# A change to a kernel

A Trainium2 kernel in raw Bass. Each change is traced through the code before it is run; then its result is given, and at the end why.

## The inputs

From the reference program:

~~~python
kernel_name = 'mk_audio_tower_d2_tok_audfeat1024_r4_10583d'
~~~

The reference program's inputs, by name, type and shape:

~~~text
x: float32 [64, 64, 256]
L0_tok_W1: float32 [1024, 256]
L0_tok_b1: float32 [256]
L0_tok_W2: float32 [256, 256]
L0_tok_b2: float32 [256]
L0_attn_w_q: float32 [256, 256]
L0_attn_w_k: float32 [256, 256]
L0_attn_w_v: float32 [256, 256]
L0_attn_w_o: float32 [256, 256]
L0_ffn_w_gate: float32 [256, 8]
L0_ffn_w_expert: float32 [256, 256]
L0_ffn_b_expert: float32 [256]
L1_attn_phazor_real: float32 [256]
L1_attn_phazor_imag: float32 [256]
L1_attn_phazor_init_real: float32 [256]
L1_attn_phazor_init_imag: float32 [256]
L1_attn_last_conv_real: float32 [256]
L1_attn_last_conv_imag: float32 [256]
L1_ffn_Wg: float32 [256, 8]
L1_ffn_W1: float32 [8, 256, 512]
L1_ffn_W2: float32 [8, 256, 512]
L1_ffn_W3: float32 [8, 512, 256]
~~~

## The kernel

This version passes the check below. Parts that the changes do not touch are left out, as marked.

~~~python
from contextlib import ExitStack
import concourse.bass as bass
from concourse import mybir
F32 = mybir.dt.float32
BF16 = mybir.dt.bfloat16
I32 = mybir.dt.int32
ALU = mybir.AluOpType
ACT = mybir.ActivationFunctionType
AX = mybir.AxisListType.X
def audio_tower_kernel(
    nc, x, W1, b1, W2, b2, w_q, w_k, w_v, w_o, w_gate, w_expert, b_expert,
    ph_re, ph_im, pi_re, pi_im, lc_re, lc_im, Wg, M1, M2, M3, out,
):
    P = 128
    B, V, T_IN = x.shape
    DM = W1.shape[1]
# ... lines 17 to 22 left out
    STEPS = TILES // TS
# ... lines 24 to 52 left out
    with ExitStack() as ctx:
# ... lines 54 to 63 left out
        ident_b = sb("ident_b", [P, P], BF16)
# ... lines 65 to 82 left out
        bias3 = sb("bias3", [P, 2, DM], BF16)
# ... lines 84 to 155 left out
        def stats(n):
            return {k: sb(f"{k}_{n}", s) for k, s in dict(
# ... lines 158 to 190 left out
        psum = ctx.enter_context(nc.psum_tensor("psum", [P, 8, 512], F32))
        bank = [psum[:, i, :] for i in range(8)]
# ... lines 193 to 207 left out
        v_tile, v_dst, v_ssm_added = (sem(n) for n in "v_tile v_dst v_ssm_added".split())
        v_chain, v_ask, v_batch_in, v_xq_rows, v_batch_att, v_oq_rows = (
            sem(n) for n in "v_chain v_ask v_batch_in v_xq_rows v_batch_att v_oq_rows".split())
        v_att_added, v_norm2, v_scales, v_qk, v_less_max, v_probsT = (
            sem(n) for n in "v_att_added v_norm2 v_scales v_qk v_less_max v_probsT".split())
# ... lines 213 to 218 left out
        v_kept, v_ffn_added, v_ranked = (sem(n) for n in "v_kept v_ffn_added v_ranked".split())
# ... lines 220 to 225 left out
        p_norm2T, p_expert, p_places, p_places2, p_norm3T, p_ssm_rows = (
            sem(n) for n in "p_norm2T p_expert p_places p_places2 p_norm3T p_ssm_rows".split())
# ... lines 228 to 257 left out
        def _(sp):
# ... lines 259 to 302 left out
            for i in range(STEPS):
                sp.wait_ge(a_norm4, TS * (i + 1))
                sp.dma_start(xs_tiles[:, TS * i:TS * (i + 1), :], X4[i]).then_inc(d_xs[i], 16)
                sp.wait_ge(v_ssm_added, i + 1)
# ... lines 307 to 313 left out
        def _(pool):
# ... lines 315 to 317 left out
            for t, v in ((ident_b, 0.0), (ident, 0.0), (tri_b, 1.0), (batch_mean, 1.0 / L), (ones_e, 1.0),
# ... lines 319 to 325 left out
            for t in (ident_b, ident):
# ... lines 327 to 466 left out
        def _(act):
# ... lines 468 to 748 left out
        def _(dve):
# ... lines 750 to 785 left out
            ln(v.tensor_scalar(bias3[:], hi, ident[:, 0:1], None, ALU.mult))
            own()
            ln(v.tensor_tensor(bias_rest, bias_rest, mid, ALU.subtract))
            ln(v.scalar_tensor_tensor(bias3[:], mid, ident[:, 1:2], bias3[:], ALU.mult, ALU.add))
            own()
            v.scalar_tensor_tensor(bias3[:], bias_rest, ident[:, 2:3], bias3[:], ALU.mult, ALU.add).then_inc(v_biases, 1)
# ... lines 792 to 1018 left out
            def ssm_added(i, S, rows):
# ... lines 1020 to 1025 left out
                r.then_inc(v_ssm_added, 1)
                dve.wait_ge(v_ssm_added, i + 1)
# ... lines 1028 to 1065 left out
            def att_added(i):
# ... lines 1067 to 1074 left out
                r.then_inc(v_att_added, 1)
                norm_stats(SD, lambda t_: H[:, TS * i + t_, :], added + [(v_att_added, i + 1)])
# ... lines 1077 to 1561 left out
        def _(pe):
            mm = nc.tensor.matmul
            tr = nc.tensor.transpose
            def layer1(i, c, lo=0, hi=STRIDE):
# ... lines 1566 to 1571 left out
                for n, r in list(enumerate(order))[lo:hi]:
# ... lines 1573 to 1579 left out
                    last = mm(bank[6 + c], W1s[:, r, P * c:P * (c + 1)],
# ... lines 1581 to 1584 left out
            def layer2(i):
# ... lines 1586 to 1589 left out
                for t in range(TS):
                    z = bank[6 + t // 2][:, DM * (t % 2):DM * (t % 2 + 1)]
                    for c in range(CH):
                        mm(z, h1T[:, c, P * t:P * (t + 1)], W2s[:, c, :], start=(c == 0), stop=False)
                    mm(z, ones_b[:], bias3[:, 0, :], start=False, stop=True).then_inc(p_layer2, 1)
            def scores(i, slot, batches):
# ... lines 1596 to 1598 left out
                for b in batches:
                    wait(pe, v_less_max, BT * i + b - 1)
                    for n in range(DBLK):
                        for t in range(TS):
                            last = mm(bank[b % 2][32 * t:32 * t + 32, 64 * n:64 * n + 64],
# ... lines 1604 to 1606 left out
            def values(i, slot, batches):
# ... lines 1608 to 1615 left out
                for h in range(NH):
                    w = TS * VW
                    for b in batches:
                        last = mm(bank[2 + h // 4][32 * b:32 * b + 32, w * (h % 4):w * (h % 4 + 1)],
# ... lines 1620 to 1640 left out
            def logits(i, z):
                pe.wait_ge(a_norm4T, i + 1)
                for t in range(TS):
                    for c in range(CH):
                        last = mm(z[:, E * t:E * (t + 1)], x4T[i][:, c, P * t:P * (t + 1)],
                                  Wgs[:, c, :], start=(c == 0), stop=(c == CH - 1))
                last.then_inc(p_logits, 1)
            def places0(i, to):
# ... lines 1649 to 1652 left out
                mm(z, tri_b[:], mk[:, here:here + TS, :], start=True, stop=False)
                for n in range(here):
                    mm(z, ones_b[:], mk[:, n:n + 1, :].to_broadcast([P, TS, E]), start=False, stop=False)
                for t in range(TS - 1):
                    last = mm(z[:, t + 1:TS, :], ones_b[:], mk[:, here + t:here + t + 1, :].to_broadcast([P, TS - 1 - t, E]),
                              start=False, stop=(t == TS - 2))
                last.then_inc(p_places, 1)
            def att_mean(i):
                pe.wait_ge(v_batch_att, i + 1)
                mm(bank[3][:, 0:2 * TS], batch_mean[:], SD["bs"][:].rearrange("p a t -> p (a t)"),
                   start=True, stop=True).then_inc(p_batch_att, 1)
            def att_columns(i):
                pe.wait_ge(v_oq_rows, i + 1)
                for c in range(CH):
                    for t in range(TS):
                        last = tr(bank[3].bitcast(BF16)[:, SN * c + P * t:SN * c + P * (t + 1)],
                                  oq[:, t, P * c:P * (c + 1)], ident_b[:])
                last.then_inc(p_oqT, 1)
            def att_proj(i):
                pe.wait_ge(a_oqT, i + 1)
                for t in range(TS):
                    for c in range(CH):
                        last = mm(bank[6 + t // 2][:, DM * (t % 2):DM * (t % 2 + 1)], oqT[:, c, P * t:P * (t + 1)],
# ... lines 1676 to 1685 left out
            def expert_rows(i, tiles=range(TS)):
                pe.wait_ge(a_norm2T, i + 1)
                pe.wait_ge(v_att_added, i + 1)
                for t in tiles:
                    wait(pe, a_expert, TS * i + t - 1)
                    z = bank[6 + t % 2]
                    mm(z[:, 0:DE], xT[:, 0, P * t:P * (t + 1)], WE[:, 0, :], start=True, stop=False)
                    mm(z[:, 0:DM], ones_b[:], bias3[:, 1, :], start=False, stop=False)
                    mm(z[:, 0:DE], xT[:, 1, P * t:P * (t + 1)], WE[:, 1, :], start=False, stop=True
                       ).then_inc(p_expert, 1)
            def batch_mean_in(i, slot):
                pe.wait_ge(v_batch_in, i + 1)
                wait(pe, v_att_rows, done(slot - 1, C_LAG))
                mm(bank[2][:, 0:TS], batch_mean[:], SB1["bs"][:, 0, :], start=True, stop=True).then_inc(p_batch_in, 1)
            def in_columns(i):
# ... lines 1701 to 1703 left out
                for c in range(CH):
                    for t in range(TS):
                        last = tr(bank[4].bitcast(BF16)[:, SN * c + P * t:SN * c + P * (t + 1)],
                                  xq[:, t, P * c:P * (c + 1)], ident_b[:])
                last.then_inc(p_xqT, 1)
            def qkv(i, slot):
# ... lines 1710 to 1715 left out
                for t in range(TS):
                    wait(pe, a_qkv, TS * i + t - 1)
                    for c in range(CH):
                        mm(bank[(3, 5)[t % 2]], xqT[:, c, P * t:P * (t + 1)],
                           WT[:, c, 0:2, :].rearrange("p w d -> p (w d)"), start=(c == 0), stop=(c == CH - 1))
                    for c in range(CH):
                        last = mm(bank[(2, 4)[t % 2]][:, 0:DM], xqT[:, c, P * t:P * (t + 1)],
# ... lines 1723 to 1727 left out
            mm(bank[2][:, 0:4], ones[:], wsum[:], start=True, stop=True).then_inc(p_abs_sum, 1)
# ... lines 1729 to 1731 left out
            for c in range(CH):
                for w in range(4):
                    for o in range(CH):
                        last = tr(bank[4 + c].bitcast(BF16)[:, DM * w + P * o:DM * w + P * (o + 1)],
                                  wter[:, w, o, P * c:P * (c + 1)], ident_b[:])
# ... lines 1737 to 1769 left out
            att_columns(0)
            layer1(3, 1, 7)
            in_columns(2)
            pe.wait_ge(a_hidden, CH * STEPS)
            att_proj(0)
            values(1, 3, range(0, 2))
            pe.wait_ge(v_att_added, 1)
            layer2(3)
            values(1, 3, range(2, BT))
            qkv(2, 3)
            wait(pe, v_less_max, BT * done(3, C_LAG))
            norm2_columns(0)
            pe.wait_ge(a_qkv, TS * 3)
            att_mean(1)
            pe.wait_ge(d_we, 48)
            pe.wait_ge(a_embed, STEPS)
            expert_rows(0)
            for slot in range(STEPS, SLOTS_OF_STEPS):
                iA, iB, iC, iD, iN, iS = (step_of(slot, lag) for lag in LAGS)
                if iN is not None and not (iN <= 1):
                    places0(iN, bank[6])
                if iB is not None:
                    batch_mean_in(iB, slot)
                if iN is not None and (iN <= 1):
                    places0(iN, bank[6])
                if iC is not None:
                    scores(iC, slot, range(0, 2))
                    scores(iC, slot, range(2, BT))
                if iD is not None:
                    att_columns(iD)
                if iB is not None:
                    in_columns(iB)
                if iD is not None:
                    wait(pe, a_expert, TS * done(slot - 1, D_LAG))
                    wait(pe, v_kept, done(slot, N_LAG))
                    att_proj(iD)
                if iB is not None:
                    qkv(iB, slot)
                if iC is not None:
                    values(iC, slot, range(0, 2))
                if iN is not None:
                    wait(pe, v_less_max, BT * done(slot, C_LAG))
                    wait(pe, a_norm2T, done(slot - 1, D_LAG))
                    norm3_columns(iN, bank[0:2])
                if iC is not None:
                    values(iC, slot, range(2, BT))
                if iD is not None:
                    wait(pe, v_less_max, BT * done(slot, C_LAG))
                    wait(pe, a_norm3T, done(slot, N_LAG))
                    norm2_columns(iD)
                    expert_rows(iD, range(0, 1))
                    if iC == 2:
                        pe.wait_ge(v_att_rows, 3)
                        att_mean(2)
                    expert_rows(iD, range(1, TS))
            def places2(n, lo, hi, counted, z):
                pe.wait_ge(v_mask2, n + 1)
                w = hi - lo + counted
                zt = z[:, 0:w * E].rearrange("p (t e) -> p t e", e=E)
                mm(zt, tri_b[:], mask2[:, lo:lo + w, :], start=True, stop=False)
                for t in range(lo + w - 1):
                    here = max(t + 1, lo)
                    last = mm(zt[:, here - lo:w, :], ones_b[:], mask2[:, t:t + 1, :].to_broadcast([P, lo + w - here, E]),
                              start=False, stop=(t == lo + w - 2))
                last.then_inc(p_places2, 1)
            def slot_tables(n, tiles, width, z):
                pe.wait_ge(a_part, n + 1)
                pe.wait_ge(v_tile, n + 1)
                for t in range(tiles):
                    pe.wait_ge(v_row, t // TS + 1)
                    for k in range(2):
                        last = mm(z[:, 0:2 * width], in_row[t // TS][:, k, t % TS, :],
                                  tables[n][:, k, t].rearrange("p w a -> p (w a)"),
                                  start=(t == 0 and k == 0), stop=(t == tiles - 1 and k == 1))
                last.then_inc(p_table, 1)
            def gate_columns(n, tiles, width, z):
                pe.wait_ge(v_gate_table, n + 1)
                for t in range(tiles):
                    for k in range(2):
                        last = mm(z[:, 0:3 * width], in_row[t // TS][:, k, t % TS, :],
# ... lines 1850 to 1876 stand in the diff
            pe.wait_ge(a_norm2T, STEPS)
            pe.wait_ge(a_norm3T, 3)
            pe.wait_ge(v_slot_expert, 1)
            pe.wait_ge(d_moe, 32)
            pe.wait_ge(d_m3, 16)
            slot_in = (d_fetch0, d_fetch1)
            def slot_rows(j, u, loads):
                pe.wait_ge(slot_in[u], loads)
                if isinstance(j, int) and j == 0:
                    pe.wait_ge(a_norm4T, 2)
                else:
                    pe.wait_ge(a_slotT, j)
                for c in range(CH):
                    last = tr(bank[0][:, P * c:P * (c + 1)], xrow[:, u, P * c:P * (c + 1)], ident[:])
                last.then_inc(p_slotT, 1)
            def slot_up(j, u):
                e = pe.value_load(exi[0:1, bass.ds(j, 1)], min_val=0, max_val=E - 1)
                pe.wait_ge(a_slotT, j + 1)
                for w, z, signal in ((M1s, bank[2], p_up_h), (M2s, bank[3], p_up_g)):
                    for c in range(CH):
                        last = mm(z, xrT[:, u, c, :], w[:, bass.ds(e, 1), c, :].rearrange("p a h -> p (a h)"),
                                  start=(c == 0), stop=(c == CH - 1))
                    last.then_inc(signal, 1)
            def slot_act(j, u):
                pe.wait_ge(v_gated, j + 1)
                if isinstance(j, int) and j == 10:
                    pe.wait_ge(v_gate_slot, 2)
                for c in range(HC):
                    last = tr(bank[4 + u][:, P * c:P * (c + 1)], sil[:, u, P * c:P * (c + 1)], ident[:])
                last.then_inc(p_actT, 1)
            def slot_down(j, u):
                e = pe.value_load(exi[0:1, bass.ds(j, 1)], min_val=0, max_val=E - 1)
                pe.wait_ge(a_actT, j + 1)
                if not (isinstance(j, int) and j < 1):
                    pe.wait_ge(a_slot_out, j)
                for c in range(HC):
                    last = mm(bank[6][:, 0:DM], actT[:, u, c, :],
                              M3s[:, bass.ds(e, 1), c, :].rearrange("p a d -> p (a d)"),
                              start=(c == 0), stop=(c == HC - 1))
                last.then_inc(p_down, 1)
            late = (bank[1], bank[7])
            def behind_act(j):
                if j == 3:
                    logits(2, bank[7])
                if j == 4:
                    places2(1, EARLY, FIRST, 1, bank[7])
                if j == 9:
                    gate_columns(1, FIRST, MORE, bank[4])
                if j == 11:
                    logits(3, bank[7])
                if j == 12:
                    places2(2, FIRST, TILES, 1, bank[1])
            def behind_up(j):
                if j == 0:
                    pe.wait_ge(v_gate_slot, 1)
                    pe.wait_ge(a_expert, TS * STEPS)
                    state_rows(2, late)
                if j == 1:
                    pe.wait_ge(v_ssm_added, 3)
                    places0(3, bank[1])
                if j == 2:
                    pe.wait_ge(v_kept, 4)
                    norm4_columns(2, late)
                if j == 4:
                    pe.wait_ge(v_ranked, 1)
                    norm3_columns(3, late)
                if j == 5:
                    pe.wait_ge(a_norm3T, STEPS)
                    slot_tables(1, FIRST, MORE, bank[7])
                if j == 8:
                    pe.wait_ge(v_src, 2)
                    state_rows(3, late)
                if j == 10:
                    pe.wait_ge(v_ssm_added, STEPS)
                    norm4_columns(3, late)
                if j == 15:
                    gate_columns(2, TILES, REST, bank[7])
            def slot_step(j, u, loads):
                slot_act(j, u)
                if isinstance(j, int):
                    behind_act(j)
                if not isinstance(j, int) or j + 2 < SLOTS:
                    slot_rows(j + 2, u, loads)
                if isinstance(j, int) and j == 14:
                    slot_tables(2, TILES, REST, bank[1])
                if isinstance(j, int) and j + 1 == FULL_EARLY:
                    pe.wait_ge(v_slot_expert, 2)
                if isinstance(j, int) and j + 1 == FULL:
                    pe.wait_ge(v_slot_expert, 3)
                if not isinstance(j, int) or j + 1 < SLOTS:
                    slot_up(j + 1, 1 - u)
# ... lines 1968 to 1973 stand in the diff
            slot_rows(1, 1, 16)
            for j in range(FULL):
                slot_step(j, j % 2, 16 * ((j + 2) // 2 + 1))
            with pe.Fori(0, (REST - 2) // 2) as t:
                slot_step(2 * t + FULL, 1, 16 * t + 16 * ((FULL + 2) // 2 + 1))
                slot_step(2 * t + FULL + 1, 0, 16 * t + 16 * ((FULL + 3) // 2 + 1))
            for j in range(SLOTS - 2, SLOTS):
                slot_step(j, j % 2, None)
_INS = ['x', 'L0_tok_W1', 'L0_tok_b1', 'L0_tok_W2', 'L0_tok_b2', 'L0_attn_w_q', 'L0_attn_w_k', 'L0_attn_w_v',
        'L0_attn_w_o', 'L0_ffn_w_gate', 'L0_ffn_w_expert', 'L0_ffn_b_expert', 'L1_attn_phazor_real',
        'L1_attn_phazor_imag', 'L1_attn_phazor_init_real', 'L1_attn_phazor_init_imag', 'L1_attn_last_conv_real',
        'L1_attn_last_conv_imag', 'L1_ffn_Wg', 'L1_ffn_W1', 'L1_ffn_W2', 'L1_ffn_W3']
_OUTS = [((64, 32, 256), 'float32')]
def kernel(**inputs):
    import numpy as _np
    import concourse.bacc as _bacc
    from concourse import mybir as _mybir
    from concourse.bass_utils import run_bass_kernel_spmd as _run
    nc = _bacc.Bacc("TRN2", target_bir_lowering=False, num_devices=1)
    arrays, args = {}, []
    for name in _INS:
        a = _np.ascontiguousarray(inputs[name])
        arrays[f"in_{name}_dram"] = a
        args.append(nc.dram_tensor(f"in_{name}_dram", a.shape, _mybir.dt.from_np(a.dtype), kind="ExternalInput").ap())
    for i, (shape, dtype) in enumerate(_OUTS):
        dt = _mybir.dt.from_np(_np.dtype(dtype))
        args.append(nc.dram_tensor(f"out_{i}_dram", shape, dt, kind="ExternalOutput").ap())
    audio_tower_kernel(nc, *args)
    r = _run(nc, [arrays], core_ids=[0])
    got = tuple(r.results[0][f"out_{i}_dram"] for i in range(len(_OUTS)))
    return got[0]
~~~

## The check

Each version is built for the chip and then run in the instruction-level simulator with its race detector on. The run must end, and the outputs must be finite and agree with the reference within bounds. A version can fail by a data race, a semaphore race, a deadlock, NaN or inf, wrong values, a read of memory that it has not written, or a refusal by the build. The simulator fills memory that was never written with NaN and refuses most reads of bytes that still belong to an earlier tile.

## Change 1, to the kernel above

~~~diff
--- before.py
+++ after.py
@@ -1850,27 +1850,38 @@
                                   gate_table[n][:, k, t].rearrange("p w a -> p (w a)"),
                                   start=(t == 0 and k == 0), stop=(t == tiles - 1 and k == 1))
                 last.then_inc(p_gate_table, 1)
+            def keep_busy(n, z):
+                for _ in range(n):
+                    mm(z, ident_b[:], bias3[:].rearrange("p a d -> p (a d)"), start=True, stop=True)
             last = STEPS - 1
             pe.wait_ge(v_att_rows, STEPS)
             state_rows(0, bank[4:6])
             att_mean(last)
             pe.wait_ge(a_expert, TS * last)
+            keep_busy(10, bank[2])
+            pe.wait_ge(v_ssm_added, 1)
+            keep_busy(10, bank[2])
             places0(2, bank[6])
             pe.wait_ge(v_ssm_added, 1)
             state_rows(1, bank[4:6])
             pe.wait_ge(a_norm3T, 2)
             pe.wait_ge(a_norm2T, last)
             norm4_columns(0, bank[0:2])
+            keep_busy(4, bank[2])
             logits(0, bank[2])
+            keep_busy(12, bank[6])
             att_columns(last)
             norm4_columns(1, bank[0:2])
             pe.wait_ge(v_kept, 3)
             att_proj(last)
             logits(1, bank[2][:, E * TS:])
             pe.wait_ge(v_ssm_added, 2)
+            keep_busy(8, bank[4])
             norm3_columns(2, bank[4:6])
             places2(0, 0, EARLY, 1, bank[2])
             norm2_columns(last)
+            pe.wait_ge(v_att_added, STEPS)
+            keep_busy(4, bank[6])
             expert_rows(last, range(0, 2))
             slot_tables(0, EARLY, FULL_EARLY, bank[3])
             expert_rows(last, range(2, TS))
@@ -1968,6 +1979,7 @@
                 if isinstance(j, int):
                     behind_up(j)
                 slot_down(j, u)
+            keep_busy(8, bank[3])
             slot_rows(0, 0, 16)
             gate_columns(0, EARLY, FULL_EARLY, bank[1])
             slot_up(0, 0)
~~~

### Trace

1. The diff by hunk.
   - It adds `keep_busy(n, z)`: n matmuls `mm(z, ident_b[:], bias3[:]…, start=True, stop=True)`, with no increment.
   - Banks filled, in order: 2 (10), a wait `v_ssm_added >= 1`, 2 (10), 2 (4), 6 (12), 4 (8), a wait `v_att_added >= STEPS`, 6 (4).
   - The last hunk adds 8 into bank 3, just before `slot_rows(0, 0, 16)`.

2. Operands. `bias3` is `[P, 2, DM]` BF16 and `ident_b` is `[P, P]` BF16. The output contract is 256 wide and `layer2` packs two DM-wide results per bank, so the free size is 512: one FP32 bank, legal for one matmul. Both inputs were used earlier by `layer2` (`bias3[:, 0, :]`) and `att_columns` (`ident_b`). No unwritten operand appears.

3. First two fills, bank 2. Earlier tenants include `values`, `qkv` and `batch_mean_in`. `pe.wait_ge(v_att_rows, STEPS)` covers the attention rows of the last step, which come after `qkv` and the batch mean that feed them. `att_mean(last)` uses bank 3. Nothing live is seen in bank 2.

4. Could the earlier wait on `v_ssm_added` hang? `state_rows(0, bank[4:6])` is issued before it, so step 0's product is available. `places0(2)` is now behind the wait; a cycle needs the vector queue to demand those places before `ssm_added(0)`. That order is left out. The later pairing, `v_ssm_added, 3` before `places0(3)`, has the same direction. No cycle is shown.

5. `keep_busy(4, bank[2])` precedes `logits(0, bank[2])`, whose first matmul has `start=True`. It clears and overwrites, and matmuls complete in order. The fill leaves no residue in the columns `logits` writes.

6. `keep_busy(12, bank[6])` follows `places0(2, bank[6])`. Has the consumer of those places finished?
   - Waits issued between them: `v_ssm_added >= 1` (already met), `a_norm3T >= 2`, `a_norm2T >= last`, and `a_norm4T >= 1` inside `logits(0)`. The preludes of `state_rows` and `norm4_columns` are left out.
   - The third release of the places is `v_kept >= 3`. It stands after `att_columns(last)` and `norm4_columns(1)`, directly before `att_proj(last)`, the old next writer of bank 6.
   - The same idiom appears with `v_kept, 4` before `norm4_columns(2, late)`, because `places0(3)` used bank 1, a member of `late`. So that wait guards the bank, and the helper is not relied on for it.
   - `a_norm4T >= 1` concerns step 0's normalised columns; it does not name step 2's places. Program order on the tensor queue says nothing about a vector read.

7. What happens there. The first of the 12 matmuls writes all 512 columns of bank 6, including the columns holding step 2's places. If the vector read is unfinished, it meets a write in the same bank and quadrant. The Trainium skill's PSUM page says two engines on one bank and quadrant at once is a collision that hardware does not arbitrate. Even without overlap in time, the read and write lack a shown ordering.

8. `keep_busy(8, bank[4])` follows `v_ssm_added >= 2`, the consumption of `state_rows(1, bank[4:6])`. It precedes `norm3_columns(2, bank[4:6])`, which rewrites the bank. This one closes.

9. `keep_busy(4, bank[6])` follows `v_att_added >= STEPS`, which releases `att_proj(last)`. `expert_rows(last)` waits for the same count and opens bank 6 with `start=True`. This one closes too.

10. `keep_busy(8, bank[3])` follows `slot_tables(0, EARLY, FULL_EARLY, bank[3])`. Intervening printed waits are `a_norm2T`, `a_norm3T`, `v_slot_expert >= 1`, `d_moe` and `d_m3`. The former next writer, `slot_up(0, 0)`, came behind `slot_in[0] >= 16` and `v_gate_table >= 1`, which the fill now precedes. Whether `v_slot_expert` implies that the table was read depends on left-out vector lines. It is a second exposed place, less certain than step 6.

11. Weighing. Operands, accumulation and banks 2 and 4 hold. Bank 6 is overwritten ahead of its printed release `v_kept >= 3`; only a hidden transitive wait through the step 0 normalisation could save it, and the placement of the explicit wait speaks against that. Bank 3 is a second possible exposure. The forecast is an unordered PSUM access, met first at the 12 fills of bank 6.

Verdict before the run: it fails with a data race (chance of passing: 30 in 100).

### Result

The version failed with a data race.

~~~text
PsumBankConflict: PSUM bank conflict (core 0): DVE READ(psum) and the earlier PE WRITE(psum) both use PSUM bank 6, partitions 0-31, and nothing orders them: the earlier instruction is PE instruction #1217 and engine DVE is only synchronized with PE instructions through #1193.
Prior Instruction I-4362 :  PE Matmult out=[dt.float32@psum_set+3072:[[4096, 128], [1, 512]]] in=[dt.bfloat16@bias3_set:[[512, 128], [1, 512]], dt.bfloat16@ident_b_set:[[128, 128], [1, 128]]] start_tensor_calc=True stop_tensor_calc=True tile_size=(128, 128) tile_position=(0, 0) 
Current Instruction I-2364 : DVE TensorScalarPtr wait:S[p_places]>=3 out=[dt.float32@tmpT_set+128:[[256, 128], [1, 32]]] in=[dt.float32@psum_set+3072:[[4096, 128], [1, 32]], 100, dt.bfloat16@mask_b_set+64:[[128, 128], [1, 32]]] op0=AluOpType.is_le reverse0=False op1=AluOpType.mult reverse1=False apply_transpose=False is_tensor_scalar_addr=False is_scalar_tensor_tensor=True is_tensor_tensor_scan=False negate_second_output=False  update:S[v_kept]++1
~~~

## Trying a fix

Step 6 found it: PE I-4362 (#1217) is a fill of bank 6 by `keep_busy(12, bank[6])`; DVE I-2364, whose `v_kept` increment releases step 2's places, still reads there. The fill belongs behind `v_kept >= 3`. Step 10's bank 3 fill likely needs `v_src >= 1`.

~~~diff
--- before.py
+++ after.py
@@ -1870,8 +1870,8 @@
             keep_busy(4, bank[2])
             logits(0, bank[2])
-            keep_busy(12, bank[6])
             att_columns(last)
             norm4_columns(1, bank[0:2])
             pe.wait_ge(v_kept, 3)
+            keep_busy(12, bank[6])
             att_proj(last)
             logits(1, bank[2][:, E * TS:])
@@ -1980,4 +1980,5 @@
                     behind_up(j)
                 slot_down(j, u)
+            pe.wait_ge(v_src, 1)
             keep_busy(8, bank[3])
             slot_rows(0, 0, 16)
~~~

The 12 fills now follow the release of step 2's places and precede `att_proj(last)`, the next tenant of bank 6, with no added wait there. For bank 3, `v_src >= 1` mirrors `v_src, 2` after `slot_tables(1)` in bank 7. The fetch awaited by `slot_rows(0, 0, 16)` likely needs it already, so a deadlock is improbable. The remaining risk is a left-out reader of bank 3 that `v_src` does not cover. Chance of passing: 82 in 100.

The patched version passed the check.

The run confirms the move: the 12 fills stay, now behind `v_kept >= 3`, and the race is cured; the patched version was not run on a chip. The move gives up filling the gap before `att_columns(last)`. The added `v_src` wait rests on a guess at left-out readers of bank 3, and no run tested the patch without it, so its need is not shown. The pass shows only that, with it in place, the check reports nothing on bank 3.

## Why change 1 failed

The rule comes from the message and from the Trainium skill's PSUM page: accesses by two engines to one bank and quadrant need an order between them. Before the change, `att_proj(last)` was the next printed writer of bank 6, and `pe.wait_ge(v_kept, 3)` protected it.

A chip would be harmed too: a fill that lands first destroys the places, and overlapping accesses raise a collision with wrong read data, as that page states.

The trace in hindsight. The forecast before the first run was right. Steps 6 and 7 decided it. The result settles step 11's doubt about a hidden transitive wait: none orders the pair.

Step 10 is false in "Intervening printed waits are `a_norm2T`, `a_norm3T`, `v_slot_expert >= 1`, `d_moe` and `d_m3`": `expert_rows(last, range(2, TS))` also stands between, adding `v_att_added` at `STEPS` and waits on `a_expert`.

Step 10's bank 3 exposure rested on left-out vector lines. It stays open: the failing run names bank 6 alone, and the patched version has the fill behind an added wait. Step 4 also rested on a left-out vector order; the patched version keeps that early wait and ends.

To carry over. When a write such as a filler matmul is inserted into a PSUM bank, find every result in the bank and quadrants it covers that another engine still has to read. Check that each such read is ordered before the new write, by a wait on the reader's increment or through other waits, and not only before the bank's old next writer.
